# A change to a kernel

A Trainium2 kernel in raw Bass. Each change is traced through the code before it is run; then its result is given, and at the end why.

## The inputs

From the reference program:

~~~python
kernel_name = 'mk_xattn_ffn_d2_seqx_r4_5a370c'
~~~

The reference program's inputs, by name, type and shape:

~~~text
x: float32 [32, 128, 256]
ctx_1024: float32 [32, 128, 256]
mask_BxS_bk1: bool [32, 128]
L0_ffn_w12: float32 [8, 1024, 256]
L0_ffn_w3: float32 [8, 256, 512]
L0_ffn_gate_w: float32 [8, 256]
L1_ffn_w1: float32 [1024, 256]
L1_ffn_b1: float32 [1024]
L1_ffn_w2: float32 [256, 1024]
L1_ffn_b2: float32 [256]
~~~

## The kernel

This version passes the check below. Parts that the changes do not touch are left out, as marked.

~~~python
from contextlib import ExitStack
import concourse.bass as bass
from concourse import mybir
ALU = mybir.AluOpType
ACT = mybir.ActivationFunctionType
DT = mybir.dt
F32, F32R, F16, BF16 = DT.float32, DT.float32r, DT.float16, DT.bfloat16
I32, U32, U8 = DT.int32, DT.uint32, DT.uint8
AX_X = mybir.AxisListType.X
P = 128
T = 32
D = 256
DC = D // P
E = 8
H = 512
HC = H // P
F = 1024
FC = F // P
Q = 4
NQ = T // Q
R = 2 * Q
NR = T // R
NB = 2 * T + E - 1
REGION = T * P + P
SPARE = E * REGION
Z_ROWS = SPARE + (E - 1) * P
ZP = 14
ZB = 4
READ = 8
# ... lines 30 to 41 left out
def after(eng, sem, count):
    if not (isinstance(count, int) and count <= 0):
        eng.wait_ge(sem, count)
# ... lines 45 to 50 left out
class Chain:
    def __init__(self, eng, sem, start):
        self.eng, self.sem, self.start, self.n = eng, sem, start, 0
    def post(self, ins):
        ins.then_inc(self.sem, 1)
        self.n += 1
    def join(self):
        self.eng.wait_ge(self.sem, self.start + self.n)
    def link(self, ins):
        self.post(ins)
        self.join()
def advance(sequence, n):
    for _ in range(n):
# ... lines 64 to 71 left out
    for _ in range(3):
# ... lines 73 to 76 left out
        chain.post(dve.scalar_tensor_tensor(out=u, in0=u, scalar=-0.5, in1=v, op0=ALU.mult, op1=ALU.mult))
        yield
        chain.join()
        chain.post(dve.scalar_tensor_tensor(out=y, in0=u, scalar=1.5, in1=y, op0=ALU.add, op1=ALU.mult))
# ... lines 81 to 93 left out
    chain.post(dve.scalar_tensor_tensor(out=var, in0=a, scalar=0.25, in1=var, op0=ALU.mult, op1=ALU.add))
# ... lines 95 to 97 left out
def at_tile(step, i, k, behind):
    shift, kk = divmod(k - behind, R)
# ... lines 100 to 102 left out
def build(nc, x, c_rows, c_turned, mask, w12, w3, gate, w1, b1, w2, b2, out):
    z_rows = nc.dram_tensor("z_rows", (Z_ROWS, 2 * D), F16, kind="Internal").ap()
    y_rows = nc.dram_tensor("expert_rows", (NB * P, D), F32, kind="Internal").ap()
    whole = ExitStack()
    with whole:
        def sbw(name, shape, dt):
            return whole.enter_context(nc.sbuf_tensor(name, shape, dt))
        def sem(name):
            return whole.enter_context(nc.semaphore(name))
        PS = whole.enter_context(nc.psum_tensor("banks", [P, 8, 512], F32))
        X1 = sbw("x_rows", [P, T, D], F32)
        ident = sbw("ident", [P, P], F32)
        ident16 = sbw("ident16", [P, P], F16)
        rowmask = sbw("rowmask", [P, T], F32)
        place = sbw("places_of_rows", [P, T, 2], U32)
        prob = sbw("prob", [P, 2, T], F32)
        moe = ExitStack()
        whole.enter_context(moe)
        def sbm(name, shape, dt):
            return moe.enter_context(nc.sbuf_tensor(name, shape, dt))
        W12 = sbm("w12_parts", [P, E, 2, DC, 2 * H], F16)
        W3H = sbm("w3_high", [P, E, HC, D], F32R)
        W3L = sbm("w3_low", [P, E, HC, D], F32R)
        blk_inv = sbm("blk_inv", [P, NB], F32)
        blk_exp = sbm("blk_exp", [P, NB], I32)
# ... lines 128 to 136 stand in the diff
    if e == E - 1:
        return w12_raw[:, :]
# ... lines 139 to 154 stand in the diff
        exp_e = sb("expert_id", [P, E + 1])
        exp_base = sb("region_row", [P, E + 1])
        put_at = sb("places_in_regions", [P, T, 2], U32)
# ... lines 158 to 192 stand in the diff
        c_in = [sem("c_in0"), sem("c_in1")]
        w12_in = [sem(f"w12_in{e}") for e in range(E)]
        w3_in0, w3_in = sem("w3_in0"), sem("w3_in")
        g_in, m_in = sem("gate_in"), sem("mask_in")
        ones_made, made, set_up = sem("ones_made"), sem("constants_made"), sem("set_up")
        x_stat, y_made, norms_made = sem("x_stat"), sem("y_made"), sem("norms_made")
        sc_made, sm_made, qp_made, x1_made, x1_stat = (sem(n) for n in (
            "scores_made", "scores_masked", "qproj_made", "x1_made", "x1_stat"))
        z_made, zh_made, zl_made, zt_made, zt_kept, lg_made = (sem(n) for n in (
            "z_made", "z_high_made", "z_low_made", "zt_made", "zt_kept", "logits_made"))
        picked, ranked, put, tables = sem("picked"), sem("ranked"), sem("places_put"), sem("block_tables")
        scattered = [sem(f"z_scattered{k}") for k in range(ZP)]
        zeros_made, tails = sem("zeros_made"), sem("tails_zeroed")
        gap, exped = sem("gap_ready"), sem("gap_exped")
        squared, totalled, scaled = sem("w12_squared"), sem("w12_totalled"), sem("w12_scaled")
        w_high, w3_high, w_low = sem("w12_high"), sem("w3_high"), sem("w_low")
        SCALE = 9
# ... lines 210 to 215 stand in the diff
        spans, col_x, col_z, batch_x, batch_z = [], {}, {}, {}, {}
        n = 0
        for b, (x0, x1, z0, z1) in enumerate(batches):
# ... lines 219 to 223 left out
            spans.append((lo, n))
# ... lines 225 to 228 left out
        ROUTES = ((0, 4), (4, 8), (8, 16), (16, 24), (24, 28), (28, 32))
        route_of = {t: r for r, (t0, t1) in enumerate(ROUTES) for t in range(t0, t1)}
        last_z = [z_step[t1 - 1] for t0, t1 in ROUTES]
        STEPS = last_z[-1] + 8
        SQUARE0 = 9
        def x_row(t):
            return X1[:, t, :]
        def raw12(e):
# ... lines 237 to 245 stand in the diff
                    after(sp, sc_made, 2 * h - 2)
                    u = h % 2
                    sp.dma_start(cT[:, 2 * u:2 * u + 2, :], ctd[:, 2 * h:2 * h + 2, :]).then_inc(c_in[u], 16)
                def load_w12(e):
                    sp.dma_start(raw12(e), w12[:, e, :]).then_inc(w12_in[e], 16)
                def load_w3(e):
                    sp.dma_start(W3L[:, e, :, :].bitcast(F32), w3[:, e, :, :]).then_inc(w3_in if e else w3_in0, 16)
                sp.dma_start(gT[:, :, :], gate).then_inc(g_in, 16)
                sp.dma_start(mf[:, :], mask).then_inc(m_in, 16)
                load_x(0)
                load_c(0)
                load_c(1)
                for g in range(1, 4):
                    load_x(g)
                for s in range(T):
                    if s % 2 == 0 and s // 2 + 2 < T // 2:
                        load_c(s // 2 + 2)
                    if s in (2, 3, 4, 5):
                        load_x(s + 2)
                    if 4 <= s < 4 + 2 * E:
                        (load_w3 if s % 2 else load_w12)(s // 2 - 2)
                sp.wait_ge(zeros_made, 1)
                sp.dma_start(z_rows[SPARE:, :].rearrange("(n p) d -> p n d", p=P),
                             zeros.unsqueeze(1).broadcast_to([P, E - 1, 2 * D])).then_inc(tails, 16)
                sp.wait_ge(tables, 2)
                _, tail = nc.values_load_multi_w_load_instructions(
                    tail_row[0:1, :], engines=(mybir.EngineType.SP,), min_val=0, max_val=SPARE - P,
# ... lines 273 to 284 stand in the diff
                pool.affine_select(out=tri[:, :], in_=ones[:, :], compare_op=ALU.is_ge, fill=0.0,
                                   base=0, pattern=[[1, P]], channel_multiplier=-1).then_inc(made, 1)
                pool.affine_select(out=ident[:, :], in_=ident[:, :], compare_op=ALU.not_equal, fill=1.0,
                                   base=0, pattern=[[-1, P]], channel_multiplier=1).then_inc(made, 1)
                pool.wait_ge(made, 2)
                pool.tensor_copy(ident16[:, :], ident[:, :]).then_inc(made, 1)
                pool.tensor_copy(ones16[:, :], ones[:, :]).then_inc(made, 1)
                pool.affine_select(out=lower16[:, :], in_=ones[:, :], compare_op=ALU.is_gt, fill=0.0,
                                   base=0, pattern=[[1, P]], channel_multiplier=-1).then_inc(made, 1)
                def iota(ap, pattern, base):
                    pool.iota(ap, pattern, base=base, channel_multiplier=0,
                              allow_small_or_imprecise_dtypes=True).then_inc(made, 1)
                iota(rev_e[:, :], [[-1, E]], E)
                iota(exp_e[:, :], [[1, E + 1]], 0)
                iota(exp_base[:, :], [[REGION, E + 1]], 0)
                iota(edge_t[:, :], [[P, T]], 0)
                iota(blk_j[:, :], [[1, NB]], 0)
                def scatter(t):
                    pool.wait_ge(put, PUT * (route_of[t] + 1))
                    pool.wait_ge(zl_made, t + 1)
                    for k in range(2):
# ... lines 306 to 316 stand in the diff
                    act.wait_ge(w12_in[e], 16)
                    cols = slice(half * 2 * H, (half + 1) * 2 * H)
                    a.activation(W3H[:, e, :, :].rearrange("p c d -> p (c d)").bitcast(BF16)[:, cols], raw12(e)[:, cols],
                                 ACT.Square, accum_out=ss[:, n:n + 1]).then_inc(squared, 1)
                def high_w12():
                    act.wait_ge(scaled, SCALE)
                    a.activation(part12(0, 0), raw12(0), ACT.Copy, scale=wsc[:, 0:1]).then_inc(w_high, 1)
                def make_y(t):
# ... lines 325 to 327 left out
                    a.activation(y[:, t % 2, :], x_row(t), ACT.Identity, scale=nsc[:, c:c + 1],
                                 bias=nbi[:, c:c + 1]).then_inc(y_made, 1)
                def make_z(t):
# ... lines 331 to 334 left out
                    a.activation(z[:, t % 2, :], x_row(t), ACT.Identity, scale=nsc[:, c:c + 1],
                                 bias=nbi[:, c:c + 1]).then_inc(z_made, 1)
                def high_z(t):
                    after(act, scattered[t % ZP], 32 * (t // ZP))
                    act.wait_ge(z_made, t + 1)
                    a.activation(zp[:, t % ZP, 0:D], z[:, t % 2, :], ACT.Copy).then_inc(zh_made, 1)
                def keep_zt(t):
                    after(act, lg_made, t - 1)
                    act.wait_ge(zt_made, t + 1)
                    a.activation(zT[:, t % 2, :], PS[:, 4 + t % 2, 0:D], ACT.Copy).then_inc(zt_kept, 1)
                for s in range(STEPS):
# ... lines 346 to 352 left out
                    if SQUARE0 <= s < SQUARE0 + 2 * E:
                        square(s - SQUARE0)
# ... lines 355 to 363 stand in the diff
                    bank = PS[:, t % 2, 0:P]
                    for c in range(DC):
                        chunk = cT[:, t % Q, c * P:(c + 1) * P]
                        pe.matmul(bank, chunk, chunk, start=(c == 0), stop=False)
                    pe.matmul(bank, ident16[:, :], ident16[:, :], start=False, stop=True).then_inc(sc_made, 1)
                def product(t):
                    after(pe, x1_made, t - 1)
                    pe.wait_ge(sm_made, t + 1)
                    pe.wait_ge(y_made, t + 1)
                    pe.matmul(PS[:, 2 + t % 2, 0:D], sm[:, t % 2, :], y[:, t % 2, :], start=True, stop=True)\
                        .then_inc(qp_made, 1)
                def turn_z(t):
                    after(pe, zt_kept, t - 1)
                    pe.wait_ge(z_made, t + 1)
                    for c in range(DC):
                        mm = pe.transpose(PS[:, 4 + t % 2, c * P:(c + 1) * P], z[:, t % 2, c * P:(c + 1) * P], ident[:, :])
                    mm.then_inc(zt_made, 1)
                def logits(t):
                    r = route_of[t]
                    t0 = ROUTES[r][0]
                    if t == t0 and r:
                        pe.wait_ge(picked, PICK * (r - 1) + 1)
                    pe.wait_ge(zt_kept, t + 1)
                    for c in range(DC):
                        mm = pe.matmul(PS[:, 6, (t - t0) * E:(t - t0 + 1) * E], zT[:, t % 2, c * P:(c + 1) * P],
                                       gT[:, c, :], start=(c == 0), stop=(c == DC - 1))
                    mm.then_inc(lg_made, 1)
                def rank(r):
                    t0, t1 = ROUTES[r]
                    tn = t1 + (t1 == T)
                    pe.wait_ge(picked, PICK * (r + 1))
# ... lines 395 to 398 left out
                    for t in range(tn - 1):
                        lo = max(t + 1, t0)
                        mm = pe.matmul(bank[:, (lo - t0) * E:], ones16[:, :],
                                       both[:, t:t + 1, :].broadcast_to([P, tn - lo, E]),
                                       start=False, stop=(t == tn - 2), skip_group_check=True)
                    mm.then_inc(ranked, 1)
                pe.wait_ge(made, 10)
                pe.wait_ge(set_up, SET_UP)
                for s in range(STEPS):
# ... lines 408 to 415 left out
                    if s == T + 2:
                        pe.wait_ge(sm_made, T)
                        pe.wait_ge(squared, 2 * E)
# ... lines 419 to 426 stand in the diff
                        dve.wait_ge(x_in[t // Q], 16)
                    v.bn_stats(stt[:, col_x[t], :], x_row(t)).then_inc(x_stat, 1)
                def mask_scores(t):
                    after(dve, qp_made, t - 1)
                    dve.wait_ge(sc_made, t + 1)
                    v.tensor_tensor(sm[:, t % 2, :], PS[:, t % 2, 0:P], tri[:, :], ALU.mult).then_inc(sm_made, 1)
                def add_product(t):
                    dve.wait_ge(qp_made, t + 1)
                    v.tensor_tensor(x_row(t), PS[:, 2 + t % 2, 0:D], x_row(t), ALU.add).then_inc(x1_made, 1)
                def x1_moments(t):
                    dve.wait_ge(x1_made, t + 1)
                    v.bn_stats(stt[:, col_z[t], :], x_row(t)).then_inc(x1_stat, 1)
# ... lines 439 to 511 left out
                def high_w3():
                    dve.wait_ge(w3_in0, 16)
                    dve.wait_ge(squared, 2)
                    v.tensor_copy(W3H[:, 0, :, :], W3L[:, 0, :, :].bitcast(F32)).then_inc(w3_high, 1)
                def low_w():
                    dve.wait_ge(w3_high, 1)
                    v.tensor_tensor(W3L[:, 0, :, :], W3L[:, 0, :, :].bitcast(F32), W3H[:, 0, :, :].bitcast(F32),
                                    ALU.subtract).then_inc(w_low, 1)
                    dve.wait_ge(w_high, 1)
                    v.scalar_tensor_tensor(out=part12(0, 1), in0=raw12(0), scalar=wsc[:, 0:1],
                                           in1=part12(0, 0), op0=ALU.mult, op1=ALU.subtract).then_inc(w_low, 1)
# ... lines 523 to 558 left out
                def put_down(r):
# ... lines 560 to 571 left out
                    assert ch.n == PUT
                def block_tables():
                    ch = Chain(dve, tables, 0)
                    last = T - ROUTES[-1][0]
                    ch.link(v.tensor_copy(n_e, PS[:, 7, last * E:(last + 1) * E]))
                    ch.post(v.tensor_tensor(tail_row[:, :], n_e, exp_base[:, 0:E], ALU.add))
                    ch.link(v.tensor_tensor(over, n_e.unsqueeze(2).broadcast_to([P, E, T]),
                                            edge_t[:, :].unsqueeze(1).broadcast_to([P, E, T]), ALU.is_gt))
                    ch.link(v.tensor_reduce(nblk, over, AX_X, ALU.add))
# ... lines 581 to 587 stand in the diff
                    ch.link(v.tensor_reduce(be, hot[:, :, 0:E], AX_X, ALU.add))
# ... lines 589 to 610 stand in the diff
                    if z1:
                        v.memset(unit[:, col_z[z0]:col_z[z1 - 1] + 1], 0.375 * Z_SCALE).then_inc(set_up, 1)
                dve.wait_ge(g_in, 16)
                v.tensor_scalar(gT[:, :, :], gT[:, :, :], 1.0 / Z_SCALE, None, ALU.mult).then_inc(set_up, 1)
                dve.wait_ge(m_in, 16)
                v.tensor_scalar(rowmask[:, :], mf[:, :], -NEG_BIG, NEG_BIG, ALU.mult, ALU.add).then_inc(set_up, 1)
# ... lines 617 to 622 left out
                for s in range(STEPS):
# ... lines 624 to 645 left out
                        x1_moments(s - 2)
                    advance(norm_links, NORM)
                    if s - 4 in last_z:
# ... lines 649 to 655 stand in the diff
                        scale()
                    if s == T + 4:
                        high_w3()
# ... lines 659 to 671 stand in the diff
        gl = sb("hidden_T_low", [P, 2, H], F32R)
        ye = sb("expert_out", [P, 2, D])
        z_in = [sem(f"z_turned{n}") for n in range(ZB)]
# ... lines 675 to 698 stand in the diff
                    load(j)
                    if j >= ZB - 1:
                        store(j - ZB + 1)
                for j in range(NB - ZB + 1, NB):
# ... lines 703 to 710 stand in the diff
                    high, low = (part_w12(W12, e, part) for part in range(2))
                    for n in range(4):
                        cols = slice(n * H, (n + 1) * H)
                        ch.link(pool.tensor_scalar(raw[:, cols], raw[:, cols], wsc[:, e:e + 1], None, ALU.mult))
                        ch.link(pool.tensor_copy(high[:, cols], raw[:, cols]))
                        ch.link(pool.tensor_tensor(low[:, cols], raw[:, cols], high[:, cols], ALU.subtract))
                    for c in range(HC):
                        ch.link(pool.tensor_copy(W3H[:, e, c, :], W3L[:, e, c, :].bitcast(F32)))
                        ch.link(pool.tensor_tensor(W3L[:, e, c, :], W3L[:, e, c, :].bitcast(F32),
# ... lines 720 to 730 stand in the diff
                        after(pe, s_made, j - 1)
                        after(pe, g_made, j - 1)
                        pe.wait_ge(z_in[j % ZB], 16 * (j // ZB) + 16)
                def up(j, u):
                    for half, made in ((0, h1_made), (1, h2_made)):
                        for hc in range(HC):
                            at = half * H + hc * P
                            n = 0
                            for c in range(DC):
# ... lines 740 to 746 stand in the diff
                def down(j, u, e):
                    pe.wait_ge(gl_made, j + 1)
                    after(pe, ye_made, j - 1)
                    n = 0
                    for c in range(HC):
                        for gg, w in ((gh, W3L), (gh, W3H), (gl, W3H)):
                            mm = pe.matmul(PS[:, 6 + u, 0:D], gg[:, u, c * P:(c + 1) * P],
                                           w[:, e, c, :].rearrange("p a d -> p (a d)"),
                                           start=(n == 0), stop=(n == 3 * HC - 1))
# ... lines 756 to 762 stand in the diff
                for j in range(NB):
                    u = j % 2
                    if j % READ == 0:
                        e = [bass.ds(n, 1) for n in block_values(mybir.EngineType.PE, blk_exp, j, E - 1)]
# ... lines 767 to 774 stand in the diff
                    act.wait_ge(h1_made, j + 1)
# ... lines 776 to 788 stand in the diff
                    u = j % 2
                    if j + 1 < NB:
                        silu(j + 1, 1 - u)
# ... lines 792 to 799 stand in the diff
                        e[:] = block_values(mybir.EngineType.DVE, blk_exp, j, E - 1)
                    dve.wait_ge(w_ready, (e[j % READ] & (E - 1)) + 1)
                    after(dve, h2_made, j - 1)
                    v.tensor_copy(win[:, u, :, :, :].rearrange("p a c h -> p (a c h)"),
                                  W12[:, bass.ds(e[j % READ], 1), :, :, :].rearrange("p b a c h -> p (b a c h)")).then_inc(win_made, 1)
                def hidden(j, u):
                    after(dve, gl_made, j)
                    dve.wait_ge(s_made, j + 1)
                    dve.wait_ge(h2_made, j + 1)
# ... lines 809 to 820 stand in the diff
                for j in range(NB):
                    u = j % 2
                    if j + 1 < NB:
                        hidden(j + 1, 1 - u)
                    if j + 3 < NB:
# ... lines 826 to 831 stand in the diff
        def sb(name, shape, dt=F32):
            return st.enter_context(nc.sbuf_tensor(name, shape, dt))
        w1q = sb("w1_ternary", [P, DC, F], F16)
        w2q = sb("w2_ternary", [P, FC, D], F16)
# ... lines 836 to 853 left out
        rows = sb("expert_rows_in", [P, R, 2, D])
# ... lines 855 to 862 left out
        stt = sb("moments1_in", [P, R, 6])
        mean, var, rst, tmp, qsc, qbi = (sb(n, [P, R]) for n in (
# ... lines 865 to 889 left out
        am, al, be, am2, k1, k2, ss = (sb("ffn_" + n, [P, R]) for n in (
            "amax", "alpha", "beta", "amax2", "k1", "k2", "squares"))
        a1, ar, ial, a2, r2, v2, tm2, ah = (sb("ffn_" + n, [P, Q]) for n in (
# ... lines 893 to 900 left out
        links2, t2_made, ht_made, ht_kept_act, ht_kept_dve, y_made, fin_made = (sem("f_" + n) for n in (
# ... lines 902 to 907 left out
        XT, BT, YS = 7, 6, (5, 0)
# ... lines 909 to 916 left out
        def at(i, k):
# ... lines 918 to 920 left out
        with nc.Block() as block:
            @block.sync
            def _(sp):
                def load(i, k):
                    after(sp, o_made, R * i + (k - (R - 1)))
                    sp.dma_start(cTs[:, k, :], ctd[:, at(i, k), :]).then_inc(c_in[k], 16)
                    sp.dma_start(cs[:, k, :], cd[:, at(i, k), :]).then_inc(c_in[k], 16)
                for k in range(R):
                    load(0, k)
                sp.dma_start(b1b[:, :], b1.partition_broadcast(P)).then_inc(b_in, 16)
                sp.dma_start(b2b[:, :], b2.partition_broadcast(P)).then_inc(b_in, 16)
                for n, w in enumerate((w1, w2)):
                    sp.dma_start(wst[:, n, :], w.rearrange("p c w -> p (c w)")).then_inc(w_in[n], 16)
                for i in range(1, NR):
                    for k in range(R):
                        load(i, k)
                for t in range(T):
                    sp.wait_ge(fin_made, t + 1)
                    sp.dma_start(od[:, t, :], fin[:, t % Q, :]).then_inc(o_out[t % Q], 16)
                sp.wait_ge(b_in, 32)
                for k in range(Q):
                    sp.wait_ge(o_out[k], 16 * NQ)
            @block.gpsimd
            def _(pool):
# ... lines 945 to 973 left out
                def add_b2(t):
# ... lines 975 to 977 left out
                    pool.tensor_tensor(xb[:, t % R, :], X1[:, t, :], b2b[:, :], ALU.add).then_inc(xb_made, 1)
# ... lines 979 to 991 left out
            def _(act):
# ... lines 993 to 1038 left out
                def keep_xt(t):
                    after(act, h_made, t - 1)
                    act.wait_ge(xt_made, t + 1)
                    a.activation(x1T[:, t % 2, :], PS[:, XT, 0:P].bitcast(F16), ACT.Identity, bias=magic[:, 2:3]).then_inc(xt_kept, 1)
# ... lines 1043 to 1076 left out
            def _(pe):
                def turn(i, k):
                    after(pe, qt_kept, R * i + (k - 1))
                    pe.wait_ge(q_made, R * i + (k + 1))
                    for c in range(DC):
                        mm = pe.transpose(PS[:, k % 2, c * P:(c + 1) * P], qs[:, k, c * P:(c + 1) * P], ident[:, :])
                    mm.then_inc(qt_made, 1)
                def scores(i, k):
# ... lines 1085 to 1087 left out
                    for c in range(DC):
                        mm = pe.matmul(PS[:, 2, 0:P], qT[:, k % 2, c * P:(c + 1) * P],
# ... lines 1090 to 1111 left out
                def mid_sums():
                    pe.wait_ge(w_sign, 2)
                    pe.wait_ge(mean_made, 2)
                    for c in range(FC):
                        mm = pe.matmul(PS[0:2, 6, 0:D], low_sel[:, :], w2q[:, c, :], start=(c == 0), stop=(c == FC - 1))
# ... lines 1117 to 1124 left out
                def turn_x(t):
                    after(pe, xt_kept, t)
                    pe.wait_ge(t1_made, t + 1)
                    for c in range(DC):
                        mm = pe.transpose(PS[:, XT, 0:P].bitcast(F16)[:, c * P:(c + 1) * P],
                                          low_half(t1[:, t % Q, c * P:(c + 1) * P]), ident16[:, :])
                    mm.then_inc(xt_made, 1)
                def turn_b(b):
                    pe.wait_ge(links1, L1 * (b + 1))
                    after(pe, bt_kept, b)
                    for n in range(Q):
                        mm = pe.transpose(PS[0:3, BT, n * P:(n + 1) * P], ial3[:, n, :].bitcast(F32), ident[:, :])
                    mm.then_inc(bt_made, 1)
                def up(t):
# ... lines 1139 to 1146 left out
                    for half in range(2):
                        mm = pe.matmul(PS[:, 1 + half, :], ialT[:, t // Q % 2, (t % Q) * P:(t % Q + 1) * P],
                                       b3[:, half * 512:(half + 1) * 512], start=False, stop=True)
                    mm.then_inc(h_made, 1)
                def turn_h(t):
                    wait_ht_kept(pe, t - 2)
                    pe.wait_ge(t2_made, t + 1)
                    for c in range(FC):
                        mm = pe.transpose(PS[:, 3 + t % 2, :].bitcast(F16)[:, c * P:(c + 1) * P],
                                          low_half(t2[:, t % 2, c * P:(c + 1) * P]), ident16[:, :])
                    mm.then_inc(ht_made, 1)
                def down(t):
# ... lines 1159 to 1162 left out
                    for c in range(FC):
                        mm = pe.matmul(bank, hT[:, t % 2, c * P:(c + 1) * P], w2q[:, c, :], start=False, stop=(c == FC - 1))
# ... lines 1165 to 1430 left out
def kernel(x, ctx_1024, mask_BxS_bk1, L0_ffn_w12, L0_ffn_w3, L0_ffn_gate_w, L1_ffn_w1, L1_ffn_b1, L1_ffn_w2, L1_ffn_b2):
# ... lines 1432 to 1436 left out
    w12, w3 = np.asarray(L0_ffn_w12), np.asarray(L0_ffn_w3)
# ... lines 1438 to 1451 left out
    for name, a in laid.items():
        a = np.ascontiguousarray(a)
        arrays[f"in_{name}"] = a
        args.append(nc.dram_tensor(f"in_{name}", a.shape, mybir.dt.from_np(a.dtype), kind="ExternalInput").ap())
# ... lines 1456 to 1459 left out
~~~

## The check

Each version is built for the chip and then run in the instruction-level simulator with its race detector on. The run must end, and the outputs must be finite and agree with the reference within bounds. A version can fail by a data race, a semaphore race, a deadlock, NaN or inf, wrong values, a read of memory that it has not written, or a refusal by the build. The simulator fills memory that was never written with NaN and refuses most reads of bytes that still belong to an earlier tile.

## Change 1, to the kernel above

~~~diff
--- before.py
+++ after.py
@@ -128,9 +128,8 @@
         blk_row = sbm("blk_row", [P, NB], I32)
         w12_raw = sbm("w12_last_in", [P, DC * 2 * H], F32)
         wsc = sbm("w12_scale", [P, E], F32)
-        attend0(nc, sem, PS, X1, ident, ident16, rowmask, place, prob, W12, W3H, W3L, w12_raw, wsc, blk_exp,
-                blk_row, blk_inv, z_rows, x, c_turned, gate, mask, w12, w3)
-        experts(nc, sem, PS, W12, W3H, W3L, w12_raw, wsc, blk_inv, blk_exp, blk_row, z_rows, y_rows)
+        layer0(nc, sem, sbm, PS, X1, ident, ident16, rowmask, place, prob, W12, W3H, W3L, w12_raw, wsc, blk_exp,
+               blk_row, blk_inv, z_rows, y_rows, x, c_turned, gate, mask, w12, w3)
         moe.close()
         layer1(nc, sem, PS, X1, ident, ident16, rowmask, prob, place, y_rows, c_rows, c_turned, b1, b2, w1, w2, out)
 def raw_w12(W12, w12_raw, e):
@@ -139,16 +138,31 @@
     return W12[:, e + 1, :, :, :].rearrange("p a c h -> p (a c h)").bitcast(F32)
 def part_w12(W12, e, part):
     return W12[:, e, part, :, :].rearrange("p c h -> p (c h)")
-def attend0(nc, sem, PS, X1, ident, ident16, rowmask, place, prob, W12, W3H, W3L, w12_raw, wsc, blk_exp, blk_row,
-            blk_inv, z_rows, xd, ctd, gate, mask, w12, w3):
+def layer0(nc, sem, sbm, PS, X1, ident, ident16, rowmask, place, prob, W12, W3H, W3L, w12_raw, wsc, blk_exp, blk_row,
+           blk_inv, z_rows, y_rows, xd, ctd, gate, mask, w12, w3):
+    first = sbm("first", [P, T, E], F16)
+    second = sbm("second", [P, T, E], F16)
+    pos = sbm("places", [P, T, 2], F32)
+    moved = sbm("moved", [P, T, E], F32)
+    gone, dl, e2, r2 = (sbm(n, [P, T], F32) for n in ("gone", "gaps", "gap_exps", "gap_sums"))
+    shift = sbm("shift", [P, E + 1], F32)
     st = ExitStack()
     with st:
         def sb(name, shape, dt=F32):
             return st.enter_context(nc.sbuf_tensor(name, shape, dt))
+        cT = sb("c_T", [P, Q, DC * P])
+        work = sb("work", [P, 7 * D + 2 * E])
+        stt = sb("moments_in", [P, 2 * T, 6])
+        msum, mdif, var, rst, tmp, nsc, nbi, unit = (sb(n, [P, 2 * T]) for n in (
+            "mean_sums", "mean_gaps", "vars", "rstds", "tmps", "norm_scales", "norm_biases", "units"))
         ones = sb("ones", [P, P])
+        tri = sb("tri", [P, P])
+        a1 = sb("route_work1", [P, 8, E])
+        a2 = sb("route_work2", [P, 8, E])
+        a3 = sb("route_work3", [P, 8, E])
+        a4 = sb("route_work4", [P, 8, E])
         ones16 = sb("ones16", [P, P], F16)
         lower16 = sb("lower16", [P, P], F16)
-        tri = sb("tri", [P, P])
         gT = sb("gate_T", [P, DC, E])
         mf = sb("mask_in", [P, T], U8)
         rev_e = sb("rev_expert", [P, E])
@@ -158,35 +172,21 @@
         tail_row = sb("tail_row", [P, E], I32)
         edge_t = sb("edges", [P, T])
         blk_j = sb("block_id", [P, NB])
-        cT = sb("c_T", [P, Q, DC * P])
-        work = sb("work", [P, 7 * D + 2 * E])
         y, z, zT = (work[:, 2 * D * n:2 * D * (n + 1)].rearrange("p (u d) -> p u d", u=2) for n in range(3))
         sm = work[:, 6 * D:7 * D].rearrange("p (u s) -> p u s", u=2)
         zp = sb("z_parts", [P, ZP, 2 * D], F16)
-        stt = sb("moments_in", [P, 2 * T, 6])
-        msum, mdif, var, rst, tmp, nsc, nbi, unit = (sb(n, [P, 2 * T]) for n in (
-            "mean_sums", "mean_gaps", "vars", "rstds", "tmps", "norm_scales", "norm_biases", "units"))
         ss = sb("square_sums", [P, 2 * E])
         tot = sb("total", [P, E])
         ti = sb("exponent", [P, E], I32)
         tj = sb("exponent_inv", [P, E], I32)
         winv = sb("w12_unscale", [P, E])
         LG = sb("logits", [P, 8, E])
-        first = sb("first", [P, T, E], F16)
-        second = sb("second", [P, T, E], F16)
         both = sb("both", [P, T, E], F16)
-        a1 = sb("route_work1", [P, 8, E])
-        a2 = sb("route_work2", [P, 8, E])
-        a3 = sb("route_work3", [P, 8, E])
-        a4 = sb("route_work4", [P, 8, E])
         m1, m2, c1, c2 = (sb(n, [P, T]) for n in ("max1", "max2", "code1", "code2"))
-        pos = sb("places", [P, T, 2])
-        sizes = [E * T, NB * (E + 1), NB * (E + 1), NB, NB, T, T, T, E, E, E, E + 1]
-        over, hot, hot2, be, br, dl, e2, r2, n_e, nblk, bend, shift = (
+        sizes = [E * T, NB * (E + 1), NB * (E + 1), NB, NB, E, E, E]
+        over, hot, hot2, be, br, n_e, nblk, bend = (
             work[:, sum(sizes[:n]):sum(sizes[:n + 1])] for n in range(len(sizes)))
-        moved = over.rearrange("p (t e) -> p t e", e=E)
         over = over.rearrange("p (e t) -> p e t", e=E)
-        gone = nsc[:, 0:T]
         hot, hot2 = (a.rearrange("p (j e) -> p j e", e=E + 1) for a in (hot, hot2))
         zeros = cT[:, 0, :].bitcast(F16)
         x_in = [sem(f"x_in{g}") for g in range(NQ)]
@@ -210,6 +210,8 @@
         SET_UP = 9
         NORM = 17
         PICK, PUT = 13, 6
+        TABLES = 17
+        TAILS = 16 * (E + 1)
         batches = ((0, 4, None, None), (4, 8, None, None), (8, 16, None, None), (16, 20, 0, 4), (20, 26, 4, 10),
                    (26, 32, 10, 16), (32, 32, 16, 22), (32, 32, 22, 28), (32, 32, 28, 32))
         batch_step = {1: 1, 2: 4, 3: 6, 4: 12, 5: 18, 6: 24, 7: 30, 8: 34}
@@ -237,9 +239,8 @@
             return raw_w12(W12, w12_raw, e)
         def part12(e, part):
             return part_w12(W12, e, part)
-        with nc.Block() as block:
-            @block.sync
-            def _(sp):
+        if True:
+            def sync0(sp):
                 def load_x(g):
                     sp.dma_start(X1[:, Q * g:Q * g + Q, :], xd[:, Q * g:Q * g + Q, :]).then_inc(x_in[g], 16)
                 def load_c(h):
@@ -273,12 +274,10 @@
                     skip_runtime_bounds_check_because="a region's first row and its count of rows, at most the number of rows")
                 for e in range(E):
                     sp.dma_start(z_rows[bass.ds(tail[e], P), :], zeros).then_inc(tails, 16)
-                sp.wait_ge(tails, 16 * (E + 1))
-                for e in range(E):
-                    sp.wait_ge(w12_in[e], 16)
-                sp.wait_ge(w3_in, 16 * (E - 1))
-            @block.gpsimd
-            def _(pool):
+                for k in range(ZP):
+                    sp.wait_ge(scattered[k], 32 * len(range(k, T, ZP)))
+                sp.wait_ge(tails, TAILS)
+            def pool0(pool):
                 pool.memset(ones[:, :], 1.0).then_inc(ones_made, 1)
                 pool.memset(ident[:, :], 0.0).then_inc(ones_made, 1)
                 pool.wait_ge(ones_made, 2)
@@ -306,11 +305,18 @@
                         pool.indirect_dma_start(z_rows[:, :], bass.IndirectOffsetOnAxis(ap=put_at[:, t, k:k + 1], axis=0),
                                                 zp[:, t % ZP, :], None).then_inc(scattered[t % ZP], 16)
                 for t in range(T):
+                    if t == ROUTES[-1][0]:
+                        pool.wait_ge(w_high, 1)
+                        pool.wait_ge(w_low, 2)
+                        pool.sem_inc(w_ready, 1)
                     scatter(t)
                 for k in range(ZP):
                     pool.wait_ge(scattered[k], 32 * len(range(k, T, ZP)))
-            @block.scalar
-            def _(act):
+                pool.wait_ge(scaled, SCALE)
+                for e in range(E):
+                    pool.wait_ge(w12_in[e], 16)
+                pool.wait_ge(w3_in, 16 * (E - 1))
+            def act0(act):
                 a = nc.scalar
                 def square(n):
                     e, half = divmod(n, 2)
@@ -355,9 +361,8 @@
                     if s == T + 4:
                         high_w12()
                 act.wait_ge(gap, 1)
-                a.activation(e2, dl, ACT.Exp).then_inc(exped, 1)
-            @block.tensor
-            def _(pe):
+                a.activation(e2[:, :], dl[:, :], ACT.Exp).then_inc(exped, 1)
+            def pe0(pe):
                 def scores(t):
                     after(pe, sm_made, t - 1)
                     pe.wait_ge(c_in[t // 2 % 2], 16 * (t // 4) + 16)
@@ -419,8 +424,8 @@
                         pe.matmul(PS[:, 0, 0:2 * E], ones[:, :], ss[:, :], start=True, stop=True).then_inc(totalled, 1)
                     if s - 5 in last_z:
                         rank(last_z.index(s - 5))
-            @block.vector
-            def _(dve):
+            later = []
+            def dve0(dve):
                 v = nc.vector
                 def x_moments(t):
                     if t % Q == 0:
@@ -581,7 +586,7 @@
                     ch.link(v.tensor_tensor_scan(bend, ones[:, 0:E], nblk, 0.0, ALU.mult, ALU.add))
                     ch.post(v.tensor_tensor(shift[:, 0:E], nblk, bend, ALU.subtract))
                     ch.link(v.tensor_scalar(shift[:, E:E + 1], bend[:, E - 1:E], -1.0, None, ALU.mult))
-                    ch.post(v.scalar_tensor_tensor(out=shift, in0=shift, scalar=float(P), in1=exp_base[:, :],
+                    ch.post(v.scalar_tensor_tensor(out=shift[:, :], in0=shift[:, :], scalar=float(P), in1=exp_base[:, :],
                                                    op0=ALU.mult, op1=ALU.add))
                     ch.link(v.tensor_tensor(hot[:, :, 0:E], blk_j[:, :].unsqueeze(2).broadcast_to([P, NB, E]),
                                             bend.unsqueeze(1).broadcast_to([P, NB, E]), ALU.is_ge))
@@ -589,22 +594,25 @@
                     ch.post(v.tensor_scalar(blk_exp[:, :], be, float(E - 1), None, ALU.min))
                     ch.link(v.tensor_tensor(hot, exp_e[:, :].unsqueeze(1).broadcast_to([P, NB, E + 1]),
                                             be.unsqueeze(2).broadcast_to([P, NB, E + 1]), ALU.is_equal))
-                    ch.link(v.tensor_tensor(hot2, hot, shift.unsqueeze(1).broadcast_to([P, NB, E + 1]), ALU.mult))
+                    ch.link(v.tensor_tensor(hot2, hot, shift[:, :].unsqueeze(1).broadcast_to([P, NB, E + 1]), ALU.mult))
                     ch.link(v.tensor_reduce(br, hot2, AX_X, ALU.add))
                     ch.link(v.scalar_tensor_tensor(out=blk_row[:, :], in0=blk_j[:, :], scalar=float(P), in1=br,
                                                    op0=ALU.mult, op1=ALU.add))
                     ch.link(v.tensor_tensor(hot2[:, :, 0:E], hot[:, :, 0:E],
                                             winv[:, :].unsqueeze(1).broadcast_to([P, NB, E]), ALU.mult))
                     ch.link(v.tensor_reduce(blk_inv[:, :], hot2[:, :, 0:E], AX_X, ALU.add))
+                    assert ch.n == TABLES
+                def places():
+                    ch = Chain(dve, tables, TABLES)
                     for k, hot_k in enumerate((first, second)):
-                        ch.link(v.tensor_tensor(moved, hot_k[:, :, :], shift[:, 0:E].unsqueeze(1).broadcast_to([P, T, E]),
+                        ch.link(v.tensor_tensor(moved[:, :, :], hot_k[:, :, :], shift[:, 0:E].unsqueeze(1).broadcast_to([P, T, E]),
                                                 ALU.mult))
-                        ch.link(v.tensor_reduce(gone, moved, AX_X, ALU.add))
-                        ch.link(v.tensor_tensor(place[:, :, k], pos[:, :, k], gone, ALU.subtract))
+                        ch.link(v.tensor_reduce(gone[:, :], moved[:, :, :], AX_X, ALU.add))
+                        ch.link(v.tensor_tensor(place[:, :, k], pos[:, :, k], gone[:, :], ALU.subtract))
                     dve.wait_ge(exped, 1)
-                    ch.link(v.tensor_scalar(r2, e2, 1.0, None, ALU.add))
-                    ch.link(v.reciprocal(prob[:, 0, :], r2))
-                    ch.link(v.tensor_tensor(prob[:, 1, :], e2, prob[:, 0, :], ALU.mult))
+                    ch.link(v.tensor_scalar(r2[:, :], e2[:, :], 1.0, None, ALU.add))
+                    ch.link(v.reciprocal(prob[:, 0, :], r2[:, :]))
+                    ch.link(v.tensor_tensor(prob[:, 1, :], e2[:, :], prob[:, 0, :], ALU.mult))
                 v.memset(unit[:, :], 0.375).then_inc(set_up, 1)
                 dve.wait_ge(set_up, 1)
                 for b, (x0, x1, z0, z1) in enumerate(batches):
@@ -649,7 +657,7 @@
                         advance(choice_links, PICK)
                         if last_z.index(s - 4) == len(ROUTES) - 1:
                             dve.wait_ge(picked, PICK * len(ROUTES))
-                            v.tensor_tensor(dl, m2[:, :], m1[:, :], ALU.subtract).then_inc(gap, 1)
+                            v.tensor_tensor(dl[:, :], m2[:, :], m1[:, :], ALU.subtract).then_inc(gap, 1)
                     if s == T:
                         v.memset(cT[:, 0, :], 0.0).then_inc(zeros_made, 1)
                     if s == T + 3:
@@ -659,13 +667,13 @@
                     if s == T + 5:
                         low_w()
                 block_tables()
-def experts(nc, sem, PS, W12, W3H, W3L, w12_raw, wsc, blk_inv, blk_exp, blk_row, z_rows, y_rows):
+                later.append(places)
     st = ExitStack()
     with st:
         def sb(name, shape, dt=F32):
             return st.enter_context(nc.sbuf_tensor(name, shape, dt))
-        zT = sb("z_turned", [P, ZB, 2 * DC, P], F16)
         win = sb("w12_of_block", [P, 2, 2, DC, 2 * H], F16)
+        zturn = sb("z_turned", [P, ZB, 2 * DC, P], F16)
         s = sb("silu_T", [P, H])
         g = sb("hidden_T", [P, H])
         gh = sb("hidden_T_high", [P, 2, H], F32R)
@@ -675,24 +683,24 @@
         ye_out = [sem("ye_out0"), sem("ye_out1")]
         h1_made, h2_made, s_made, g_made = (sem("moe_" + n) for n in ("h1", "h2", "silu", "hidden"))
         win_made = sem("moe_w12_of_block")
-        gh_made, gl_made, y_made, ye_made = (sem("moe_" + n) for n in ("hidden_high", "hidden_low", "y", "ye"))
+        gh_made, gl_made, yo_made, ye_made = (sem("moe_" + n) for n in ("hidden_high", "hidden_low", "y", "ye"))
         w_ready, w_steps = sem("moe_experts_ready"), sem("moe_w_steps")
         def block_values(eng, table, j, most):
             _, found = nc.values_load_multi_w_load_instructions(
                 table[0:1, j:min(j + READ, NB)], engines=(eng,), min_val=0, max_val=most,
                 skip_runtime_bounds_check_because="sums of counts that are at most the number of rows or experts")
             return found
-        with nc.Block() as block:
-            @block.sync
-            def _(sp):
+        if True:
+            def sync1(sp):
                 def load(j):
                     after(sp, h2_made, j - ZB + 1)
-                    sp.dma_start_transpose(zT[:, j % ZB, :, :], z_rows[bass.ds(rows[j], P), :]).then_inc(z_in[j % ZB], 16)
+                    sp.dma_start_transpose(zturn[:, j % ZB, :, :], z_rows[bass.ds(rows[j], P), :]).then_inc(z_in[j % ZB], 16)
                 def store(j):
                     u = j % 2
                     sp.wait_ge(ye_made, j + 1)
                     sp.dma_start(y_rows[j * P:(j + 1) * P, :], ye[:, u, :]).then_inc(ye_out[u], 16)
                 rows = []
+                sp.wait_ge(tables, TABLES)
                 for j in range(NB):
                     if j % READ == 0:
                         rows += block_values(mybir.EngineType.SP, blk_row, j, Z_ROWS - P)
@@ -703,8 +711,7 @@
                     store(j)
                 sp.wait_ge(ye_out[0], 16 * (NB // 2 + 1))
                 sp.wait_ge(ye_out[1], 16 * (NB // 2))
-            @block.gpsimd
-            def _(pool):
+            def pool1(pool):
                 def prepare(e):
                     ch = Chain(pool, w_steps, 20 * (e - 1))
                     raw = raw_w12(W12, w12_raw, e)
@@ -720,11 +727,9 @@
                                                    W3H[:, e, c, :].bitcast(F32), ALU.subtract))
                     assert ch.n == 20
                     pool.sem_inc(w_ready, 1)
-                pool.sem_inc(w_ready, 1)
                 for e in range(1, E):
                     prepare(e)
-            @block.tensor
-            def _(pe):
+            def pe1(pe):
                 def may_go_up(j):
                     if j < NB:
                         pe.wait_ge(win_made, j + 1)
@@ -740,7 +745,7 @@
                                 for zp, wp in ((0, 0), (1, 0), (0, 1)):
                                     k = zp * DC + c
                                     mm = pe.matmul(PS[:, 1 + half + 2 * u, hc * P:(hc + 1) * P],
-                                                   win[:, u, wp, c, at:at + P], zT[:, j % ZB, k, :],
+                                                   win[:, u, wp, c, at:at + P], zturn[:, j % ZB, k, :],
                                                    start=(n == 0), stop=(n == 3 * DC - 1))
                                     n += 1
                         mm.then_inc(made, 1)
@@ -756,7 +761,15 @@
                             n += 1
                             if n == 3 * HC - 2:
                                 may_go_up(j + 2)
-                    mm.then_inc(y_made, 1)
+                    mm.then_inc(yo_made, 1)
+                pe.wait_ge(sm_made, T)
+                pe.wait_ge(x1_made, T)
+                pe.wait_ge(zt_kept, T)
+                pe.wait_ge(scaled, SCALE)
+                pe.wait_ge(picked, PICK * len(ROUTES))
+                pe.wait_ge(w3_high, 1)
+                pe.wait_ge(w_low, 2)
+                pe.wait_ge(tables, TABLES)
                 may_go_up(0)
                 up(0, 0)
                 may_go_up(1)
@@ -767,8 +780,7 @@
                     if j + 1 < NB:
                         up(j + 1, 1 - u)
                     down(j, u, e[j % READ])
-            @block.scalar
-            def _(act):
+            def act1(act):
                 a = nc.scalar
                 def silu(j, u):
                     after(act, g_made, j)
@@ -776,13 +788,14 @@
                     a.activation(s[:, :], PS[:, 1 + 2 * u, :], ACT.Silu, scale=blk_inv[:, j:j + 1])\
                         .then_inc(s_made, 1)
                 def round_g(j, u):
-                    after(act, y_made, j - 1)
+                    after(act, yo_made, j - 1)
                     act.wait_ge(g_made, j + 1)
                     a.activation(gh[:, u, :], g[:, :], ACT.Copy).then_inc(gh_made, 1)
                 def keep_y(j, u):
                     after(act, ye_out[u], 8 * (j - u))
-                    act.wait_ge(y_made, j + 1)
+                    act.wait_ge(yo_made, j + 1)
                     a.activation(ye[:, u, :], PS[:, 6 + u, 0:D], ACT.Copy).then_inc(ye_made, 1)
+                act.wait_ge(tables, TABLES)
                 silu(0, 0)
                 round_g(0, 0)
                 for j in range(NB):
@@ -792,8 +805,7 @@
                     if j + 1 < NB:
                         round_g(j + 1, 1 - u)
                     keep_y(j, u)
-            @block.vector
-            def _(dve):
+            def dve1(dve):
                 v = nc.vector
                 def hold(j, u):
                     if j % READ == 0:
@@ -809,12 +821,18 @@
                     v.scalar_tensor_tensor(out=g[:, :], in0=PS[:, 2 + 2 * u, :], scalar=blk_inv[:, j:j + 1],
                                            in1=s[:, :], op0=ALU.mult, op1=ALU.mult).then_inc(g_made, 1)
                 def rest_g(j, u):
-                    after(dve, y_made, j - 1)
+                    after(dve, yo_made, j - 1)
                     dve.wait_ge(gh_made, j + 1)
                     v.tensor_tensor(gl[:, u, :], g[:, :], gh[:, u, :].bitcast(F32), ALU.subtract).then_inc(gl_made, 1)
                 e = []
+                dve.wait_ge(tables, TABLES)
+                dve.wait_ge(tails, TAILS)
+                dve.wait_ge(exped, 1)
+                dve.wait_ge(w_high, 1)
+                dve.wait_ge(w_low, 2)
                 hold(0, 0)
                 hold(1, 1)
+                later[0]()
                 hidden(0, 0)
                 hold(2, 0)
                 rest_g(0, 0)
@@ -826,6 +844,27 @@
                         hold(j + 3, 1 - u)
                     if j + 1 < NB:
                         rest_g(j + 1, 1 - u)
+        with nc.Block() as block:
+            @block.sync
+            def _(sp):
+                sync0(sp)
+                sync1(sp)
+            @block.gpsimd
+            def _(pool):
+                pool0(pool)
+                pool1(pool)
+            @block.scalar
+            def _(act):
+                act0(act)
+                act1(act)
+            @block.tensor
+            def _(pe):
+                pe0(pe)
+                pe1(pe)
+            @block.vector
+            def _(dve):
+                dve0(dve)
+                dve1(dve)
 def layer1(nc, sem, PS, X1, ident, ident16, rowmask, prob, place, y_rows, cd, ctd, b1, b2, w1, w2, od):
     st = ExitStack()
     with st:
~~~

### Trace

1. The hunks in order.
 - `attend0` and `experts` become `layer0`.
 - `first`, `second`, `pos`, `moved`, `gone`, `dl`, `e2`, `r2`, `shift` move to `moe`; the phase-one scratch is reordered.
 - `TABLES = 17` and `TAILS = 16 * (E + 1)` appear.
 - SP waits on `scattered` and `tails`; Pool takes over the `scaled`, `w12_in` and `w3_in` waits and the first `w_ready` increment.
 - `places` is split from `block_tables` and runs in `dve1`.
 - The expert `zT` becomes `zturn` and its `y_made` becomes `yo_made`.
 - PE, ACT, DVE and SP get waits at the seam; one Block replaces two.

2. Late binding. The phase-one bodies run after the second part has assigned its names. Does a second-part name replace one still needed? `zT` and `y_made` are used by both and have been renamed. `s` and `g` are now tensors, but `for s in range(STEPS)` and `for g in range(1, 4)` bind locals inside their own functions, and `zp` in `for zp, wp` is local to `up`. `st` and `sb` are rebound after their allocations. `w_ready` in `pool0` is bound before the Block runs. No printed collision remains.

3. Counts. `block_tables` posts n_e, tail_row, over, nblk (4), bend, shift, shift tail (7), shift scaled, hot, be, blk_exp (11), hot, hot2, br, blk_row (15), hot2, blk_inv (17). This equals `TABLES`. The tails are one spare DMA plus eight, 9*16 = 144 = `TAILS`. `places` starts its Chain at 17 and adds 9. All increments of `tables` come from DVE in order, so a wait for 17 is met by the seventeenth.

4. Space. Persistent bytes per partition: X1 32768; ident, ident16, rowmask, place, prob 1408; W12 65536; W3H and W3L 65536; three block tables 852; raw 8192; wsc 32: 174324. The new group is 512+512+256+1024+512+36 = 2852, giving 177176. The expert scratch is 16384+4096+2048+2048+4096+4096+2048 = 34816, total 211992. Phase-one scratch is about 34.2 KB, hence smaller. The Trainium skill's SBUF page leaves about 208 KiB. Rounding to 32 bytes adds about 40, so about 800 bytes remain. It fits, narrowly.

5. The first scratch closes before the second opens, so addresses are reused, and no Block end separates them. By offsets:
 - `win` 0..16384 covers cT (4096), work (to 11328), stt, the eight statistics arrays (to 14912), ones, tri, a1, part of a2.
 - `zturn` to 20480 covers the rest of a2..a4, ones16, lower16, gT, the iotas, put_at, tail_row, blk_j and the start of zp.
 - s, g, gh and gl lie on zp, whose end is near 32708; ye lies on ss, winv, LG, both, m1 and the rest.

6. Who may still read under `win` when `hold(0, 0)` writes? The zero DMA reads cT: closed by `dve.wait_ge(tails, TAILS)`. ACT reads nsc, nbi and z: closed by the `exped` wait, which is ACT's last phase-one instruction; the skill's PSUM page calls the ScalarE queue strict FIFO. PE reads of sm and y close through `qp_made`, zT through the logits that choices consume, `ones` through `totalled` before `scaled`. DVE's own block_tables reads are chained and joined at 17.

7. Who may still read under `zturn`? SP issues `load(0)` after all fourteen `scattered` waits, the tails wait and `tables` 17. For k=0 the wait is 32*3 = 96 (t=0,14,28); for k=13 it is 64. Those end the DMA reads of put_at and zp. tail_row was loaded by SP itself. The last rank must finish before `n_e` is copied from bank 7, so ones16, lower16 and both are free. These waits also put every write of z_rows before the transposes read it.

8. The later buffers. `silu(0, 0)` needs `h1_made` 1, from PE after `z_in[0]` 16, after SP's waits; so s, g, gh and gl inherit the scatter order. ye needs `yo_made`, later still, and winv was last read before 17.

9. PSUM. `up` writes banks 1 to 4, `down` 6 and 7. Old readers: banks 0/1 close with `sm_made` T, 2/3 with `x1_made` T, 4/5 with `zt_kept` T, bank 0's totals with `scaled`, 6 with `picked` 78, 7 with `tables` 17. All are waited before `up(0, 0)`.

10. Can `places` read stale bytes after `win` covers the scratch? It reads first, second, pos, shift and e2, and writes moved, gone, r2, place, prob. All live outside the reused scratch, and e2 is behind `exped`. place and prob are consumed in layer1 only.

11. Weights. `prepare(1)` overwrites W12 slot 1, which is raw expert 0. Its readers are `square(0)`, `square(1)`, `high_w12` and `low_w`; Pool waited `w_high` 1 and `w_low` 2 at t=28. For e=7 the raw data is w12_raw, landed by `w12_in[7]`. W3H served as junk for squares, and `scaled` follows `totalled`, which follows all 16 squares. W3L for 1..7 is behind `w3_in` 112; expert 0 went through DVE with `w3_in0`. PE reads W3 of e after `win_made`, itself after `w_ready`.

12. Could Pool's halt at t=28 lock? DVE must reach step 37 and ACT step 36. ACT's last zp reuse, t=31, needs scatter 17, already issued; nothing in those steps printed needs scatter 28. SP's tails need `tables` 2, while DVE waits tails only after 17. DVE then waits `w_ready`; Pool's prepares need nothing of dve1. `places` needs `exped`, which needs `gap`, posted earlier. No cycle appears.

13. Work views: eight sizes, 256+639+639+71+71+24 = 1700 of 1808; eight names match. The operands keep their dtypes and engines, with `gone` and `moved` plain fp32 tiles.

14. The riskiest new access is the `win` copy over cT and work without a Block boundary. Its closing lines are the `tables`, `tails` and `exped` waits before `hold(0, 0)`. The narrow space margin and the unprinted uses of renamed views are the residual risks. The forecast is a pass.

Verdict before the run: it passes the check (chance of passing: 83 in 100).

### Result

The version passed the check. It also gave the right result on a Trainium2 chip.

## Why change 1 passed

A near version failed with a data race:

~~~text
PsumBankConflict: PSUM bank conflict (core 0): Activation READ(banks) and the earlier PE WRITE(banks) both use PSUM bank 6, partitions 0-31, and nothing orders them: the earlier instruction is PE instruction #478 and engine Activation is only synchronized with PE instructions through #466.
Prior Instruction I-3371 :  PE Matmult out=[dt.float32@banks_set+3072:[[4096, 128], [1, 256]]] in=[dt.float32r@w3_high_set:R[PE_tmp_3368][[8192, 128], [1, 256]], dt.float32r@hidden_T_low_set+384:[[1024, 128], [1, 128]]] start_tensor_calc=False stop_tensor_calc=True tile_size=(128, 128) tile_position=(0, 0)  update:S[moe_y]++1
[cut]
~~~

From that version to this one:

~~~diff
--- before.py
+++ after.py
@@ -684,5 +684,5 @@
         h1_made, h2_made, s_made, g_made = (sem("moe_" + n) for n in ("h1", "h2", "silu", "hidden"))
         win_made = sem("moe_w12_of_block")
-        gh_made, gl_made, y_made, ye_made = (sem("moe_" + n) for n in ("hidden_high", "hidden_low", "y", "ye"))
+        gh_made, gl_made, yo_made, ye_made = (sem("moe_" + n) for n in ("hidden_high", "hidden_low", "y", "ye"))
         w_ready, w_steps = sem("moe_experts_ready"), sem("moe_w_steps")
         def block_values(eng, table, j, most):
@@ -762,5 +762,5 @@
                             if n == 3 * HC - 2:
                                 may_go_up(j + 2)
-                    mm.then_inc(y_made, 1)
+                    mm.then_inc(yo_made, 1)
                 pe.wait_ge(sm_made, T)
                 pe.wait_ge(x1_made, T)
@@ -789,10 +789,10 @@
                         .then_inc(s_made, 1)
                 def round_g(j, u):
-                    after(act, y_made, j - 1)
+                    after(act, yo_made, j - 1)
                     act.wait_ge(g_made, j + 1)
                     a.activation(gh[:, u, :], g[:, :], ACT.Copy).then_inc(gh_made, 1)
                 def keep_y(j, u):
                     after(act, ye_out[u], 8 * (j - u))
-                    act.wait_ge(y_made, j + 1)
+                    act.wait_ge(yo_made, j + 1)
                     a.activation(ye[:, u, :], PS[:, 6 + u, 0:D], ACT.Copy).then_inc(ye_made, 1)
                 act.wait_ge(tables, TABLES)
@@ -822,5 +822,5 @@
                                            in1=s[:, :], op0=ALU.mult, op1=ALU.mult).then_inc(g_made, 1)
                 def rest_g(j, u):
-                    after(dve, y_made, j - 1)
+                    after(dve, yo_made, j - 1)
                     dve.wait_ge(gh_made, j + 1)
                     v.tensor_tensor(gl[:, u, :], g[:, :], gh[:, u, :].bitcast(F32), ALU.subtract).then_inc(gl_made, 1)
~~~

The easiest place to break is the name `y_made`. `layer0` now holds both phases in one function, and `sync0` to `dve1` run only inside the final Block, after every assignment. The decider is Python's late binding, a fact of the code: a name assigned twice means the later object in all bodies.

In the near version `y_made` was rebound to the semaphore named `moe_y`. `make_y` then incremented it once per tile in `act0`, leaving 32 before the expert phase. `keep_y`'s `wait_ge(y_made, j + 1)` was met by those counts for every j up to 31, whether or not `down` had finished.

The message fits this. The PE matmul carries `S[moe_y]++1` and writes offset 3072 = 6*512, bank 6, and Activation reads that bank while synchronized with PE only through #466, not #478. The reading instruction is cut from the message, but `keep_y`'s read of `PS[:, 6 + u, 0:D]` is the one printed Activation read of bank 6 in `layer0`. The gap of 12 is the 3*HC matmuls of one `down`, so Activation was ordered after `up` but not after `down`. The Trainium skill's PSUM page makes two engines on one bank and quadrant at the same time an error.

`yo_made` in the definition, the `mm.then_inc(yo_made, 1)` and the waits of `round_g`, `keep_y` and `rest_g` keeps the two counts apart. Before the merge, `attend0` and `experts` were separate functions, which protected the shared name.

The trace in hindsight. The forecast was right. Step 2 decided it: it asked whether a second-part name replaces one still needed, and closed `zT` and `y_made` by their renames. It did not follow what a shared `y_made` would do, namely 32 stale counts. Step 14 called the `win` copy the riskiest access; the near run broke at the name instead.

Step 1 is wrong in one word: Pool takes over only the `w12_in` and `w3_in` waits from SP, while its `scaled` wait is new and the first `w_ready` increment was already Pool's and only moves earlier. The sums hold on recount: 17 posts, 144, 211992 bytes, 1700 of 1808. The pass settles the narrow space doubt and shows no deadlock at the t=28 Pool wait. Steps 6, 7, 9 and 11 rested partly on left-out lines: the `ranked` wait before `n_e`, and `scaled` following `totalled`.

To carry over. When two functions whose bodies run later are merged into one, list every name both assign, semaphores first, and check that each closure still reaches the object it meant; a shared counter lets earlier increments satisfy later waits.
